# A change to a kernel

A Trainium2 kernel in raw Bass. Each change is traced through the code before it is run; then its result is given, and at the end why.

## The inputs

From the reference program:

~~~python
kernel_name = 'mk_gnn_resnorm_d1_gnn_r32_ce6c53'
~~~

The reference program's inputs, by name, type and shape:

~~~text
x: float32 [3125, 128]
src: int32 [53125]
dst: int32 [53125]
edge_attr_64: float32 [53125, 64]
L0_gnn_u: float32 [1, 4]
L0_gnn_W1: float32 [192, 128]
L0_gnn_b1: float32 [128]
L0_gnn_g1: float32 [128]
L0_gnn_be1: float32 [128]
L0_gnn_W2: float32 [256, 256]
L0_gnn_b2: float32 [256]
L0_gnn_g2: float32 [256]
L0_gnn_be2: float32 [256]
L0_gnn_Wl: float32 [256, 128]
L0_gnn_bl: float32 [128]
~~~

## The kernel

This version passes the check below. Parts that the changes do not touch are left out, as marked.

~~~python
from contextlib import ExitStack
import concourse.bass as bass
from concourse import mybir
F32 = mybir.dt.float32
BF16 = mybir.dt.bfloat16
I32 = mybir.dt.int32
ALU = mybir.AluOpType
ACT = mybir.ActivationFunctionType
AX_X = mybir.AxisListType.X
P = 128
EPS = 1e-5
TINY = 1e-20
TILES = 4
GROUP = TILES * P
U = 4
KEEP = 3
WIN = 64
BEYOND = 64
WIDE = 256
PE_FROM, PE_TO = 1, 19
PE_TILES = 2
PORTIONS = [(0, 7), (7, 14), (14, 21), (21, 25)]
def gnn_kernel(nc, x, src, dst, ea, W1, b1, g1, be1, W2, b2, g2, be2, Wl, bl, out):
    N, F = x.shape
    E, FE = ea.shape
    H2 = W2.shape[1] // P
    NT = 25
    PN = N // NT
    NG = (E + GROUP - 1) // GROUP
    NI = NG // U
    assert F == P and FE * 2 == P and NT * PN == N and NG == NI * U and H2 == 2
    LAST = E - (NG - 1) * GROUP
    LP = LAST // TILES
    LR = LAST - LP * TILES
    PAD = N
    YROWS = 25 * P
    NB = (N + WIDE) // WIDE
    NAGG = NB * WIDE
    assert NAGG >= N + WIN and NI % 2 == 0
    CH = 4 * PN
    CHUNKS = [(c, min(CH, N - c)) for c in range(0, N, CH)]
    NC = len(CHUNKS)
    DVE_MEAN = 2
    DVE_RELU = 6
    BATCH = [(t, min(4, NT - t)) for t in range(0, NT, 4)]
    DVE_NORM = [int(3 <= b < len(BATCH) - 1) for b in range(len(BATCH))]
    POOL_Z = list(range(1, len(BATCH) - 1))
    XLOADS = [BATCH[0:1], BATCH[1:2], BATCH[2:4], BATCH[4:]]
    YSAVES = [BATCH[0:2], BATCH[2:4], BATCH[4:6], BATCH[6:]]
    ytab = nc.dram_tensor("ytab", (YROWS, F), F32, kind="Internal").ap()
    h2x_dram = nc.dram_tensor("h2x_dram", (NT, P, H2 * PN), F32, kind="Internal").ap()
    spill = nc.dram_tensor("spill", (NI, P, TILES * F), F32, kind="Internal").ap()
    rc_dram = nc.dram_tensor("rc_dram", (N,), F32, kind="Internal").ap()
    hot_dram = nc.dram_tensor("hot_dram", (NI, P, U * TILES * WIN), BF16, kind="Internal").ap()
    ctx = ExitStack()
    with ctx:
        def sb(name, shape, dt=F32):
            return ctx.enter_context(nc.sbuf_tensor(name, shape, dt))
        def pb(name, shape):
            return ctx.enter_context(nc.psum_tensor(name, shape, F32))
        def sem(name):
            return ctx.enter_context(nc.semaphore(name))
        GF = TILES * F
# ... lines 64 to 70 left out
        ear = work2[:, 0:2, :]
        eat = work2[:, 2:4, :]
# ... lines 73 to 75 left out
        agg = sb("agg", [P, NAGG])
        cnt = sb("cnt", [P, NAGG])
# ... lines 78 to 80 left out
        ident = sb("ident", [P, P])
        w1x = sb("w1x", [P, F])
        w1e = sb("w1e", [P, 2, F])
# ... lines 84 to 91 left out
        RCN = NI // 2 - 5
        XTP = NT // RCN
        CUTS = [(0, PN // 16 * 16), (PN // 16 * 16, PN)]
        ROWS = [(0, (NG - 1) // 16 * 16), ((NG - 1) // 16 * 16, NG - 1)]
        NODEIN = 16 * ((H2 + len(CUTS)) * (RCN + 1) + 3 + 3 * H2)
        TAB = 16 * (len(CUTS) * len(YSAVES) + 1)
# ... lines 98 to 102 left out
        def tail(n):
            nonlocal at
            at -= n
            return res[:, at:at + n]
# ... lines 107 to 123 left out
        def head(n):
            nonlocal near
            near += n
            return res[:, near - n:near]
# ... lines 128 to 140 left out
        mv3 = head(NT * 2)
        rs3 = head(NT)
        nm3 = head(NT)
        colh = head(16)
        mv2 = head(2 * H2)
        assert H2 * N + NT * F + (H2 + H2 + 1) * P <= 9 * KEEP * GF and near <= (NI - 3) * KEEP * GF
        w2x = agg[:, 0:H2 * P]
        h2x = agg[:, H2 * P:H2 * P + H2 * PN]
        hot012 = agg[:, GF:GF + 21 * PE_TILES * P // 2].bitcast(BF16).rearrange("p (t e) -> p t e", t=21)
        assert H2 * P + H2 * PN <= GF and PORTIONS[-1] == (21, NT) and len(PORTIONS) == U
        def node_hot(t):
            return hot012[0:PN, t, :] if t < 21 else hot3[0:PN, t - 21, :]
        assert NT == NI - 1 and all((i + 1) * KEEP * GF <= NI * KEEP * GF - N + i * PN for i in range(NT))
        psT = [pb(f"psT{i}", [P, 512]) for i in range(2)]
        psH = [pb(f"psH{i}", [P, GF]) for i in range(2)]
        psC = [pb(f"psC{i}", [P, GF]) for i in range(2)]
        psS = pb("psS", [P, 512])
        psX = pb("psX", [P, 512])
        psA = [psH[0], psH[1], psC[0], psC[1]]
        psG = psC[1][:, 0:PE_TILES * F]
        negu = psX[:, 0:F].unsqueeze(1).broadcast_to([P, TILES, F])
        BANK = [psT[0], psT[1], psS] + psA
        s_x = [sem(f"x_loaded{k}") for k in range(len(XLOADS))]
        s_w1x = sem("w1x_loaded")
        s_w = sem("w_loaded")
# ... lines 166 to 173 left out
        s_rowt = sem("rows_turned")
        s_idx = sem("indices_ready")
        s_yhi = sem("y_high_part")
        s_ylow = sem("y_low_parts")
# ... lines 178 to 183 left out
        s_xt = sem("xt_ready")
        s_yps = sem("y_psum")
        s_ysb = sem("y_ready")
        s_zr = sem("zeros_ready")
        s_tab = sem("table_written")
        x_out = sem("w2_x_copied")
        x_saved = sem("w2_x_saved")
        ea_loaded = [sem(f"ea_loaded{i}") for i in range(2)]
        ea_turned = sem("ea_turned")
        eat_ready = sem("eat_ready")
        prod_ready = sem("ea_product_ready")
        gathered = [sem(f"gathered{i}") for i in range(U)]
        h_ready = sem("h_ready")
        sq_ready = sem("sq_ready")
        h_summed = sem("h_summed")
        sq_summed = sem("sq_summed")
        s_folded = sem("sums_folded")
        spilled = sem("spilled")
        hotb_ready = sem("hotb_ready")
        cnt_ps = sem("cnt_psum_ready")
        cnt_added = sem("cnt_added")
        s_set = sem("memory_preset")
        s_bn1 = sem("bn1_chain")
        s_sqrt1 = sem("bn1_sqrt")
        s_uin = sem("diag_u_ready")
# ... lines 209 to 261 left out
        def c(i, n=1):
            return col[:, i:i + n]
        def resg(i, q):
            return res[:, bass.ds((i * KEEP + q) * GF, GF)]
        def slot(i, q):
            return resg(i, q) if q < KEEP else away
        def sq_fold(k):
            return sq[:, 0, k * F:(k + 1) * F]
        def tiles(g):
            return g.rearrange("p (j f) -> p j f", j=TILES)
        def gathers_in(i, taken):
            if taken:
                return 16 * (TILES - PE_TILES) * (i + 1) + 16 * PE_TILES * PE_FROM
            if isinstance(i, int) and i < PE_FROM:
                return 16 * TILES * (i + 1)
            return 16 * TILES * (i + 1) - 16 * PE_TILES * (PE_TO - PE_FROM)
        def first(i, q, back_by):
            return isinstance(i, int) and U * i + q < back_by
        def normalise(act, b, zv, zov):
            t0, n = BATCH[b]
            act.wait_ge(s_ln, b + 1)
            for t in range(t0, t0 + n - DVE_NORM[b]):
                act.activation(zov[:, t, :], zv[:, t, :], ACT.Identity, bias=nm3[0:PN, t:t + 1],
                               scale=rs3[0:PN, t:t + 1]).then_inc(s_zo, 1)
        def counts_out(q):
            q.dma_start(cntc[0:PN, :], cnt[0:1, 0:N]).then_inc(s_cc, 16)
        def counts_to_dram(q):
            q.wait_ge(s_rc, 2)
            q.dma_start(rc_dram.rearrange("(p t) -> p t", t=NT), cntc[0:PN, :]).then_inc(s_rcd, 16)
        def counts_back(q):
            q.wait_ge(s_rcd, 16)
            for part in range(2):
                cut = slice(part * NAGG // 2, min(N, (part + 1) * NAGG // 2))
                q.dma_start(cnt[:, cut], rc_dram[cut].partition_broadcast(P)).then_inc(s_rcb, 16)
        def invert_counts(dve):
            dve.wait_ge(s_cc, 16)
            dve.tensor_scalar(cntc[0:PN, :], cntc[0:PN, :], 1.0, None, ALU.max).then_inc(s_rc, 1)
            dve.wait_ge(s_rc, 1)
            dve.reciprocal(cntc[0:PN, :], cntc[0:PN, :]).then_inc(s_rc, 1)
        def general(dve, resg):
# ... lines 302 to 310 left out
            dve.tensor_tensor(loc[:, :, :], loc[:, :, :],
                              psT[0][:, 0:NG].unsqueeze(1).broadcast_to([P, TILES, NG]), ALU.add).then_inc(g_iota, 1)
            with dve.Fori(0, NI) as i:
                for q in range(U):
# ... lines 315 to 321 left out
                    with dve.Fori(0, NB) as b:
# ... lines 323 to 327 left out
                        dve.wait_ge(g_hot, NB * g + b + 1)
                        dve.tensor_scalar(now, now, float(WIDE), None, ALU.add).then_inc(g_iota, 1)
                        dve.wait_ge(g_summed, NB * g + b + 1)
                        a = agg[:, bass.ds(b * WIDE, WIDE)]
                        n = cnt[:, bass.ds(b * WIDE, WIDE)]
                        dve.tensor_tensor(a, a, psH[0][:, 0:WIDE], ALU.add)
                        dve.tensor_tensor(n, n, psH[1][:, 0:WIDE], ALU.add).then_inc(g_added, 1)
                        dve.wait_ge(g_added, NB * g + b + 1)
            none = res[:, NI * KEEP * GF - NAGG:NI * KEEP * GF]
            dve.tensor_scalar(none, cnt[:, :], 0.0, None, ALU.is_equal).then_inc(g_added, 1)
            dve.wait_ge(g_added, NB * NG + 1)
            dve.sem_inc(s_masked, 1)
# ... lines 340 to 346 left out
        def _(sp):
# ... lines 348 to 353 left out
            sp.wait_ge(s_w, 1)
            sp.dma_start(w1e[0:FE, 0, :], W1[F:F + FE, :]).then_inc(s_cols, 16)
            sp.dma_start(w1e[FE:P, 1, :], W1[F:F + FE, :]).then_inc(s_cols, 16)
            sp.dma_start(w2x, W2[0:F, :]).then_inc(s_cols, 16)
            for k, v in ((C_G, g1), (C_BE, be1), (C_B1, b1)):
                sp.dma_start(c(k), v.rearrange("(p a) -> p a", a=1)).then_inc(s_cols, 16)
            sp.wait_ge(s_zr, 1)
            sp.dma_start(ytab[N:YROWS, :], zeros[0:YROWS - N, :]).then_inc(s_tab, 16)
            def load_ea(i, q):
                if not first(i, q, 2):
                    sp.wait_ge(ea_turned, U * i + q - 1)
                s = ea_loaded[q % 2]
                sp.dma_start(ear[:, q % 2, :],
                             ea[bass.ds((i * U + q) * GROUP, GROUP), :].rearrange(
                                 "(p j) f -> p (j f)", j=TILES)).then_inc(s, 16)
# ... lines 369 to 373 left out
            for part in YSAVES:
# ... lines 375 to 377 left out
                for a, b in CUTS:
                    sp.dma_start(yv[a:b, t:t + n, :], ysv[a:b, t:t + n, :]).then_inc(s_tab, 16)
            def load_src(i):
                if not (isinstance(i, int) and i == PE_FROM):
                    sp.wait_ge(src_down, i - PE_FROM)
                    sp.sem_inc(slot_passed, 1)
                sp.dma_start(srcb, src[bass.ds((i * U + U - 1) * GROUP, GROUP)].partition_broadcast(P)
                             ).then_inc(src_loaded, 16)
# ... lines 386 to 400 left out
            for q in range(U - 1):
                load_ea(NI - 1, q)
            sp.wait_ge(ea_turned, NG - 2)
            sp.wait_ge(s_tab, TAB)
            e0 = (NG - 1) * GROUP
            s = ea_loaded[1]
# ... lines 407 to 421 left out
            def load_hot(i, par):
                sp.dma_start((hotb, hotb2)[par][:, :, :].rearrange("p q w -> p (q w)"),
                             hot_dram[bass.ds(i, 1), :, :].rearrange("a p w -> (a p) w")
                             ).then_inc(hot_back[par], 16)
            def load_back(i):
                sp.wait_ge(m_ready, U * i + 1)
                sp.sem_inc(slot_passed, 1)
                sp.wait_ge(reload, 16 * (i + 1))
                sp.sem_inc(slot_passed, 1)
                sp.dma_start(resg(i, 0), spill[bass.ds(i + 1, 1), :, :].rearrange("a p f -> (a p) f")
                             ).then_inc(reload, 16)
            h2v = h2.rearrange("p (h t c) -> p h t c", h=H2, t=NT)
            xnv2 = xn[0:PN, :].rearrange("p (t f) -> p t f", t=NT)
            def load_nodes(k, half):
                for h in range(H2 if half == 0 else 0):
                    sp.dma_start(h2v[:, h, bass.ds(k * XTP, XTP), :],
                                 h2x_dram[bass.ds(k * XTP, XTP), :, h * PN:(h + 1) * PN].rearrange("t p c -> p t c")
                                 ).then_inc(s_nodein, 16)
                if half == 1:
                    for a, b in CUTS:
                        sp.dma_start(xnv2[a:b, bass.ds(k * XTP, XTP), :],
                                     x[bass.ds(k * XTP * PN, XTP * PN), :].rearrange("(t p) f -> p t f", p=PN)[a:b]
                                     ).then_inc(s_nodein, 16)
            def load_rest():
                for h in range(H2):
                    sp.dma_start(h2v[:, h, RCN * XTP:NT, :],
                                 h2x_dram[RCN * XTP:NT, :, h * PN:(h + 1) * PN].rearrange("t p c -> p t c")
                                 ).then_inc(s_nodein, 16)
                for a, b in CUTS:
                    sp.dma_start(xnv2[a:b, RCN * XTP:NT, :],
                                 x[RCN * XTP * PN:N, :].rearrange("(t p) f -> p t f", p=PN)[a:b]).then_inc(s_nodein, 16)
            def load_weights():
                sp.dma_start(w2, W2[F:2 * F, :]).then_inc(s_nodein, 16)
                sp.dma_start(wl.rearrange("p (k c) -> p k c", k=H2), Wl.rearrange("(k p) c -> p k c", k=H2)
                             ).then_inc(s_nodein, 16)
                sp.dma_start(blr[0:PN, :], bl.partition_broadcast(PN)).then_inc(s_nodein, 16)
# ... lines 458 to 464 left out
                def load_step(i, par):
                    sp.wait_ge(hotf_ready, U * (i - 1))
                    sp.sem_inc(slot_passed, 1)
                    load_hot(i, par)
                    load_back(i - 1)
# ... lines 470 to 510 left out
        def _(pool):
            pool.memset(srow.bitcast(I32), PAD)
            pool.memset(drow.bitcast(I32), PAD).then_inc(s_rowset, 1)
            pool.memset(ident[:, :], 0.0).then_inc(s_pool, 1)
            pool.wait_ge(s_pool, 1)
            pool.affine_select(out=ident[:, :], in_=ident[:, :], compare_op=ALU.not_equal, fill=1.0, base=0,
                               pattern=[[-1, P]], channel_multiplier=1).then_inc(s_ident, 1)
            pool.memset(zeros, 0.0).then_inc(s_zr, 1)
            pool.iota(iota[:, :], [[1, WIN]], base=0, channel_multiplier=0,
                      allow_small_or_imprecise_dtypes=True)
            pool.memset(onesb[:, :], 1.0)
            pool.memset(ones[:, :], 1.0)
            pool.memset(epsc[:, :], EPS)
            pool.iota(down, [[0, 1]], base=0, channel_multiplier=-NT, allow_small_or_imprecise_dtypes=True)
            pool.memset(cnt[:, :], 0.0)
            pool.drain().then_inc(s_set, 1)
            pool.wait_ge(s_tab, TAB)
            pool.wait_ge(s_idx, 1)
            def gather(i, q):
                g = U * i + q
                if g >= U:
                    pool.wait_ge(h_ready, g - U + 1)
                if q == KEEP and i:
                    pool.wait_ge(spilled, 16 * i)
                    pool.wait_ge(sq_ready, g - U + 1)
                    pool.wait_ge(h_summed, g - U + 1)
                if i == NI - 1 and q == 0:
                    pool.wait_ge(cnt_ps, NT)
                rows = res[:, (i * KEEP + q) * GF:(i * KEEP + q + 1) * GF] if q < KEEP else away
                for j in range(TILES - PE_TILES if q == U - 1 and PE_FROM <= i < PE_TO else TILES):
                    pool.indirect_dma_start(
                        rows[:, j * F:(j + 1) * F], None, ytab,
                        bass.IndirectOffsetOnAxis(ap=srci[:, j, g:g + 1], axis=0)
                    ).then_inc(gathered[q], 16)
            for i in range(NI):
                for q in range(U):
                    gather(i, q)
            def add_window(i, q):
                g = U * i + q
                base = nc.values_load(basei[0:1, bass.ds(g, 1)], engines=(mybir.EngineType.Pool,), min_val=0,
                                      max_val=N, skip_runtime_bounds_check_because="dst holds node numbers")
                pool.wait_ge(wsum_ready, g + 1)
                if not first(i, q, 1):
                    pool.wait_ge(agg_added, g)
                w = agg[:, bass.ds(base, WIN)]
                pool.tensor_tensor(w, w, wsum[:, q, :], ALU.add).then_inc(agg_added, 1)
            wide = pool.value_load(rowi[0:1, 0:1], min_val=0, max_val=N)
            pool.wait_ge(agg_set, 2)
            pool.tensor_scalar(agg[:, :], agg[:, :], c(C_U), -1.0, ALU.mult, ALU.mult).then_inc(agg_set, 1)
            pool.wait_ge(agg_set, 3)
            with pool.If(wide < WIN):
# ... lines 562 to 575 left out
            pool.wait_ge(s_nodein, NODEIN)
            pool.tensor_scalar(nbl[0:PN, :], blr[0:PN, :], -1.0, None, ALU.mult).then_inc(s_bl, 1)
            for t in range(NT):
                rows = xn[0:PN, t * F:(t + 1) * F]
# ... lines 580 to 588 left out
        def _(pe):
            pe.wait_ge(s_ident, 1)
            def turn_lists():
                pe.wait_ge(s_rowf, 2)
                for k, r in enumerate((srowf, drowf)):
                    rv = r[0:NG, :].rearrange("g (p j) -> g j p", j=TILES)
                    for j in range(TILES):
                        last = pe.transpose((psS, psX)[k][:, j * NG:(j + 1) * NG], rv[:, j, :], ident[0:NG, 0:NG])
                    last.then_inc(s_rowt, 1)
                pe.transpose(psT[0][0:1, 0:NG], rowst[0:NG, 0:1], ident[0:NG, 0:NG])
                pe.transpose(psT[1][0:1, 0:NG], rowst[0:NG, 2:3], ident[0:NG, 0:NG]).then_inc(s_rowt, 1)
            xv = xn0[0:PN, :].rearrange("p (t f) -> p t f", t=NT)
            xtv = xt0.rearrange("f (p t) -> f t p", t=NT)
            def turn_x(b):
                t0, n = BATCH[b]
                pe.wait_ge(s_x[next(k for k, part in enumerate(XLOADS) if BATCH[b] in part)], 16 * len(CUTS))
                if b >= 2:
                    pe.wait_ge(s_xt, b - 1)
                for t in range(n):
                    last = pe.transpose(psC[b % 2][:, t * PN:(t + 1) * PN], xv[:, t0 + t, :], ident[0:PN, 0:PN])
                last.then_inc(s_xps, 1)
            LISTS = len(BATCH) - 1
            turn_x(0)
            for b, (t0, n) in enumerate(BATCH):
# ... lines 613 to 624 left out
                last.then_inc(s_yps, 1)
            pe.wait_ge(s_idx, 1)
            pe.wait_ge(s_set, 1)
            pe.wait_ge(s_wsgn, 2)
            def take_rows(i, q):
                n = U * (i - PE_FROM) + q
                if q == 0:
                    pe.wait_ge(rows_out, i - PE_FROM + 1)
                pe.wait_ge(nodes_hot, n + 1)
                for t in range(*PORTIONS[q]):
                    for a in range(PE_TILES):
                        for k in range(3):
                            last = pe.matmul(psG[:, a * F:(a + 1) * F], node_hot(t)[:, a * P:(a + 1) * P],
                                             ypart[0:PN, k, t, :], start=(t == 0 and a == 0 and k == 0), stop=False)
                last.then_inc(nodes_used, 1)
            def product(i, q, taking):
                g = U * i + q
                onto_rows = taking and q == U - 1
                pe.wait_ge(ea_loaded[q % 2], 16 * (2 * i + q // 2 + 1) if not (isinstance(i, int) and g == NG - 1)
                           else 16 * (2 * i + q // 2 + 4))
                if not first(i, q, 2):
                    pe.wait_ge(eat_ready, g - 1)
                for b in range(2):
                    last = pe.transpose(psT[q % 2][:, b * P:(b + 1) * P], ear[:, q % 2, b * P:(b + 1) * P], ident[:, :])
                last.then_inc(ea_turned, 1)
                if onto_rows:
                    take_rows(i, q)
                pe.wait_ge(eat_ready, g + 1)
                if not first(i, q, 2):
                    pe.wait_ge(h_ready, g - 1)
                for b in range(2):
                    last = pe.matmul(psG if onto_rows and b else psH[q % 2][:, b * 2 * F:(b + 1) * 2 * F],
                                     eat[:, q % 2, b * P:(b + 1) * P], w1e[:, :, :].rearrange("p a f -> p (a f)"),
                                     start=not (onto_rows and b), stop=True)
                last.then_inc(prod_ready, 1)
            def counts(i):
                turned_out = not (isinstance(i, int) and i == NI - 1)
                pe.wait_ge(hotb_ready, U * (i + 1))
                if not (isinstance(i, int) and i == 0):
                    pe.wait_ge(cnt_added, U * i)
                for q in range(U):
                    for j in range(TILES):
                        last = pe.matmul(psC[0][:, q * WIN:(q + 1) * WIN], onesb[:, :], hotb[:, q, j * WIN:(j + 1) * WIN],
                                  start=(j == 0), stop=(j == TILES - 1))
                for h in range(H2 if turned_out else 0):
                    last = pe.matmul(psC[0][:, U * WIN + h * PN:U * WIN + (h + 1) * PN], w2x[:, h * P:(h + 1) * P],
                              xt0[:, bass.ds(i * PN, PN)], start=True, stop=True)
                last.then_inc(cnt_ps, 1)
            def edge_step(i, taking):
                for q in range(U):
                    product(i, q, taking)
                    if taking and q < U - 1:
                        take_rows(i, q)
                counts(i)
            pe.sem_inc(nodes_used, U)
            edge_step(0, False)
            pe.wait_ge(s_ylow, 2)
            with pe.Fori(PE_FROM, PE_TO) as i:
                edge_step(i, True)
            with pe.Fori(PE_TO, NI - 1) as i:
                edge_step(i, False)
            edge_step(NI - 1, False)
            for k in range(2):
                pe.wait_ge(s_folded, k + 1)
                last = pe.matmul(psT[0][:, k:k + 1], sq_fold(k), ones[:, :], start=True, stop=True)
            last.then_inc(s_folded, 1)
            pe.wait_ge(s_uin, 1)
            pe.matmul(psX[:, 0:F], work[:, 3, F:2 * F], work[:, 3, 0:F], start=True, stop=True).then_inc(s_ups, 1)
            wide = pe.value_load(rowi[0:1, 0:1], min_val=0, max_val=N)
            def window_sum(i, q):
                g = U * i + q
                pe.wait_ge(m_ready, g + 1)
                pe.wait_ge(hotf_ready, g + 1)
                if not first(i, q, 4):
                    pe.wait_ge(wsum_ready, g - 3)
                for j in range(TILES):
                    n = min(WIN + BEYOND, (TILES - j) * WIN)
                    last = pe.matmul(psA[q][:, 0:n], mx[:, q, j * F:(j + 1) * F], hotf[:, q, j * WIN:j * WIN + n],
                                     start=(j == 0), stop=(j == TILES - 1))
                last.then_inc(summed, 1)
# ... lines 705 to 711 left out
            with pe.Else():
                pe.wait_ge(g_base, 1)
                pe.matmul(psT[0][:, 0:NG], work[0:1, 3, F:2 * F], work[0:1, 2, 0:NG], start=True,
                          stop=True).then_inc(g_base, 1)
                with pe.Fori(0, NG) as g:
                    with pe.Fori(0, NB) as b:
# ... lines 718 to 732 left out
            for k, (n, h) in enumerate(prods):
                c0, cw = CHUNKS[n]
                if n < DVE_MEAN:
                    pe.wait_ge(s_mean, n + 1)
                else:
                    pe.wait_ge(s_meanp, n + 1 - DVE_MEAN)
                if k >= len(BANK):
                    pe.wait_ge(s_h2, k - len(BANK) + 1)
                pe.matmul(BANK[k % len(BANK)][:, 0:cw], w2[:, h * P:(h + 1) * P], agg[:, c0:c0 + cw], start=True,
                          stop=True).then_inc(s_h2ps, 1)
            pe.wait_ge(s_h2, len(prods))
            for b, (t0, n) in enumerate(BATCH):
                pe.wait_ge(s_h2r, b + 1 if b < DVE_RELU else H2 * (b + 1) - DVE_RELU)
                pe.wait_ge(s_h2rd, min(b + 1, DVE_RELU))
                if b >= 4:
                    pe.wait_ge(s_relu, b - 3)
                for t in range(n):
                    o = BANK[b % 4][0:PN, t * F:(t + 1) * F]
                    for h in range(H2):
                        n0 = h * N + (t0 + t) * PN
                        last = pe.matmul(o, h2r[:, n0:n0 + PN], wl[:, h * F:(h + 1) * F], start=(h == 0),
                                         stop=(h == H2 - 1))
                last.then_inc(s_ops, 1)
        @block.scalar
        def _(act):
            act.dma_start(w1x[:, :], W1[0:F, :]).then_inc(s_w1x, 16)
            act.dma_start(gbc, g1.partition_broadcast(P)).then_inc(s_w1x, 16)
            act.wait_ge(s_rowset, 1)
            for r, d in ((srow, src), (drow, dst)):
                for a, b in ROWS:
                    act.dma_start(r[a:b, :].bitcast(I32),
                                  d[a * GROUP:b * GROUP].rearrange("(g e) -> g e", e=GROUP)).then_inc(s_rows, 16)
                act.dma_start(r[NG - 1:NG, 0:LAST].bitcast(I32),
                              d[(NG - 1) * GROUP:E].rearrange("(g e) -> g e", g=1)).then_inc(s_rows, 16)
            for b, (t, n) in enumerate(BATCH):
                act.wait_ge(s_yps, b + 1)
                act.activation(ysb[0:PN, t * F:(t + n) * F], psH[b % 2][0:PN, 0:n * F], ACT.Copy).then_inc(s_ysb, 1)
            act.wait_ge(s_ysb, len(BATCH))
            act.activation(ypart[0:PN, 0, :, :].rearrange("p t f -> p (t f)"), ysb[0:PN, :], ACT.Copy
                           ).then_inc(s_yhi, 1)
            def turned(i, q):
                g = U * i + q
                act.wait_ge(ea_turned, g + 1)
                if not first(i, q, 2):
                    act.wait_ge(prod_ready, g - 1)
                act.activation(eat[:, q % 2, :], psT[q % 2][:, 0:2 * P], ACT.Copy).then_inc(eat_ready, 1)
            def squares(i, q):
                g = U * i + q
                act.wait_ge(h_ready, g + 1)
                if q == KEEP:
                    act.dma_start(spill[bass.ds(i, 1), :, :].rearrange("a p f -> (a p) f"), away).then_inc(spilled, 16)
                elif q == KEEP - 1:
                    act.wait_ge(hotb_ready, U * i + U)
                    act.dma_start(hot_dram[bass.ds(i, 1), :, :].rearrange("a p w -> (a p) w"),
                                  hotb[:, :, :].rearrange("p q w -> p (q w)")).then_inc(hot_saved, 16)
                if not first(i, q, 2):
                    act.wait_ge(sq_summed, g - 1)
                act.activation(sq[:, q % 2, :], slot(i, q), ACT.Square).then_inc(sq_ready, 1)
            def x_product_out(i):
                act.wait_ge(cnt_ps, i + 1)
                if not (isinstance(i, int) and i == 0):
                    act.wait_ge(x_saved, 16 * i)
                act.activation(h2x, psC[0][:, U * WIN:U * WIN + H2 * PN], ACT.Copy).then_inc(x_out, 1)
                act.wait_ge(x_out, i + 1)
                act.dma_start(h2x_dram[bass.ds(i, 1), :, :].rearrange("a p c -> (a p) c"), h2x).then_inc(x_saved, 16)
            def less_partition(i):
                act.wait_ge(src_loaded, 16 * (i - PE_FROM + 1))
                if not (isinstance(i, int) and i == PE_FROM):
                    act.wait_ge(nodes_hot, U * (i - PE_FROM))
                act.activation(srcd.rearrange("p (j e) -> p j e", j=PE_TILES),
                               srcb.rearrange("p (e j) -> p j e", j=TILES)[:, TILES - PE_TILES:TILES, :],
                               ACT.Identity, bias=down).then_inc(src_down, 1)
            def rows_taken(i):
                act.wait_ge(prod_ready, U * (i + 1))
                act.wait_ge(spilled, 16 * i)
                act.wait_ge(h_summed, U * i)
                act.activation(away[:, GF - PE_TILES * F:GF], psG, ACT.Copy).then_inc(rows_out, 1)
            def edge_step(i, taken, spread):
                for q in range(U):
                    if taken and q == U - 1:
                        rows_taken(i)
                    if q < U - 1:
                        turned(i, q + 1)
                    elif not (isinstance(i, int) and i == NI - 1):
                        turned(i + 1, 0)
                    if q == 0 and not (isinstance(i, int) and i == 0):
                        x_product_out(i - 1)
                    if isinstance(i, int) and U * i + q == 0:
                        act.wait_ge(s_ylow, 1)
                        act.activation(ypart[0:PN, 1, :, :].rearrange("p t f -> p (t f)"), xn0[0:PN, :], ACT.Copy
                                       ).then_inc(s_yhi, 1)
                    squares(i, q)
                    if q == 1 and spread:
                        less_partition(i + 1)
            act.wait_ge(s_idx, 1)
            turned(0, 0)
            act.sem_inc(rows_out, 1)
            edge_step(0, False, True)
            act.wait_ge(s_tab, TAB)
            with act.Fori(PE_FROM, PE_TO - 1) as i:
                edge_step(i, True, True)
            edge_step(PE_TO - 1, True, False)
            with act.Fori(PE_TO, NI - 1) as i:
                edge_step(i, False, False)
            edge_step(NI - 1, False, False)
            act.wait_ge(s_bn1, 4)
            act.activation(c(C_SD), c(C_V), ACT.Sqrt).then_inc(s_sqrt1, 1)
            wide = act.value_load(rowi[0:1, 0:1], min_val=0, max_val=N)
            def hot_rows(i, q, par, uses):
                g = U * i + q
                if q == 0:
                    act.wait_ge(hot_back[par], 16 * uses)
                if not first(i, q, 4):
                    act.wait_ge(summed, g - 3)
                act.activation(hotf[:, q, :], (hotb, hotb2)[par][:, q, :], ACT.Copy).then_inc(hotf_ready, 1)
            def window_out(i, q):
                g = U * i + q
                act.wait_ge(summed, g + 1)
                if not first(i, q, 4):
                    act.wait_ge(agg_added, g - 3)
                act.activation(wsum[:, q, :], psA[q][:, 0:WIN], ACT.Copy).then_inc(wsum_ready, 1)
            def spread_step(i, par, uses):
                for q in range(U):
                    hot_rows(i, q, par, uses)
                    if q >= 2:
                        window_out(i, q - 2)
                    elif not (isinstance(i, int) and i == 0):
                        window_out(i - 1, q + 2)
            act.wait_ge(prod_ready, NG)
            with act.If(wide < WIN):
                for par in range(2):
# ... lines 864 to 884 left out
            def relu(n):
                c0, cw = CHUNKS[n]
                for h in range(H2 if n >= DVE_RELU else 1):
                    act.activation(h2r[:, h * N + c0:h * N + c0 + cw], h2[:, h * N + c0:h * N + c0 + cw], ACT.Relu,
                                   bias=colh[:, 12 + h:13 + h], scale=colh[:, 10 + h:11 + h]).then_inc(s_h2r, 1)
# ... lines 890 to 894 left out
                               ).then_inc(s_sqrt3, 1)
                if b >= 1:
                    normalise(act, b - 1, zv, zov)
            normalise(act, len(BATCH) - 1, zv, zov)
        @block.vector
        def _(dve):
            chain = [0]
            def link(ins):
                chain[0] += 1
                ins.then_inc(s_dv, 1)
                dve.wait_ge(s_dv, chain[0])
            dve.memset(w1e[:, :, :], 0.0).then_inc(s_w, 1)
            dve.wait_ge(s_w1x, 32)
            link(dve.tensor_scalar(sgn, gbc, 0.0, 2.0, ALU.is_ge, ALU.mult))
            link(dve.tensor_scalar(sgn, sgn, -1.0, None, ALU.add))
            dve.tensor_tensor(w1x[:, :], w1x[:, :], sgn, ALU.mult).then_inc(s_wsgn, 1)
            xtv = xt0.rearrange("f (p t) -> f t p", t=NT)
            def turned_x(b):
                t0, n = BATCH[b]
                dve.wait_ge(s_xps, b + 1)
                dve.tensor_copy(xtv[:, t0:t0 + n, :], psC[b % 2][:, 0:n * PN].rearrange("f (t p) -> f t p", t=n)
                                ).then_inc(s_xt, 1)
            turned_x(0)
            turned_x(1)
            dve.wait_ge(s_rows, 96)
            dve.tensor_copy(srowf[0:NG, :], srow[0:NG, :].bitcast(I32))
            link(dve.tensor_copy(drowf[0:NG, :], drow[0:NG, :].bitcast(I32)))
            turned_x(2)
            dve.tensor_reduce(rowst[0:NG, 0:1], drowf[0:NG, :], AX_X, ALU.min)
            turned_x(3)
            link(dve.tensor_reduce(rowst[0:NG, 1:2], drowf[0:NG, :], AX_X, ALU.max))
            turned_x(4)
            dve.tensor_scalar(drowf[0:NG, :], drowf[0:NG, :], rowst[0:NG, 0:1], None, ALU.subtract).then_inc(s_rowf, 1)
            dve.tensor_tensor(rowst[0:NG, 2:3], rowst[0:NG, 1:2], rowst[0:NG, 0:1], ALU.subtract).then_inc(s_rowf, 1)
            for b in range(5, len(BATCH)):
# ... lines 930 to 939 left out
            link(dve.tensor_copy(basei[0:1, :], psT[0][0:1, 0:NG]))
            dve.memset(col[:, C_M:C_M + 1], 0.0).then_inc(s_idx, 1)
            def onehot_b(i, q):
                g = U * i + q
                if q == 0 and not (isinstance(i, int) and i == 0):
                    dve.wait_ge(cnt_ps, i)
                    dve.wait_ge(hot_saved, 16 * i)
                dve.tensor_tensor(hotb[:, q, :].rearrange("p (j w) -> p j w", j=TILES),
                                  iota[:, :].unsqueeze(1).broadcast_to([P, TILES, WIN]),
                                  loc[:, :, bass.ds(g, 1)].broadcast_to([P, TILES, WIN]), ALU.is_equal).then_inc(hotb_ready, 1)
            def add_counts(i):
                dve.wait_ge(cnt_ps, i + 1)
                if not (isinstance(i, int) and i == NI - 1):
                    dve.wait_ge(x_out, i + 1)
                for q in range(U):
                    g = U * i + q
                    base = dve.value_load(basei[0:1, bass.ds(g, 1)], min_val=0, max_val=N)
                    if not first(i, q, 1):
                        dve.wait_ge(cnt_added, g)
                    w = cnt[:, bass.ds(base, WIN)]
                    dve.tensor_tensor(w, w, psC[0][:, q * WIN:(q + 1) * WIN], ALU.add).then_inc(cnt_added, 1)
            def make_h(i, q, taken):
                g = U * i + q
                n = (TILES - PE_TILES if taken and q == U - 1 else TILES) * F
                dve.wait_ge(prod_ready, g + 1)
                dve.wait_ge(gathered[q], gathers_in(i, taken) if q == U - 1 else 64 * (i + 1))
                if n < GF:
                    dve.wait_ge(rows_out, i - PE_FROM + 2)
                dve.tensor_tensor(slot(i, q)[:, 0:n], psH[q % 2][:, 0:n], slot(i, q)[:, 0:n], ALU.add
                                  ).then_inc(h_ready, 1)
            def node_onehots(i, q):
                n = U * (i - PE_FROM) + q
                if q == 0:
                    dve.wait_ge(src_down, i - PE_FROM + 1)
                dve.wait_ge(nodes_used, n + 1)
                for t in range(*PORTIONS[q]):
                    last = dve.tensor_scalar(node_hot(t), srcd[0:PN, :], float(t), None, ALU.is_equal)
                last.then_inc(nodes_hot, 1)
            def sum_h(i, q):
                g = U * i + q
                dve.wait_ge(h_ready, g + 1)
                if not first(i, q, 1):
                    dve.wait_ge(h_summed, g)
                dve.tensor_tensor(psS[:, :], slot(i, q), psS[:, :], ALU.add).then_inc(h_summed, 1)
            def sum_sq(i, q):
                g = U * i + q
                dve.wait_ge(sq_ready, g + 1)
                if not first(i, q, 1):
                    dve.wait_ge(sq_summed, g)
                dve.tensor_tensor(psX[:, :], sq[:, q % 2, :], psX[:, :], ALU.add).then_inc(sq_summed, 1)
            def fold(k, ps):
                dve.tensor_reduce(sq_fold(k), ps[:, :].rearrange("p (j f) -> p f j", j=TILES), AX_X, ALU.add
                                  ).then_inc(s_folded, 1)
            def low_part(k):
                dve.wait_ge(s_yhi, k + 1)
                dve.tensor_tensor((xn0[0:PN, :], ypart[0:PN, 2, :, :].rearrange("p t f -> p (t f)"))[k],
                                  (ysb, xn0)[k][0:PN, :], ypart[0:PN, k, :, :].rearrange("p t f -> p (t f)"),
                                  ALU.subtract).then_inc(s_ylow, 1)
            def edge_step(i, taken, taking_on):
                for q in range(U):
                    make_h(i, q, taken)
                    if isinstance(i, int) and U * i + q == 0:
                        low_part(1)
                    if taken and q < 2:
                        node_onehots(i, q + 2)
                    elif taking_on and q >= 2:
                        node_onehots(i + 1, q - 2)
                    if q < U - 1:
                        onehot_b(i, q + 1)
                    elif not (isinstance(i, int) and i == NI - 1):
                        onehot_b(i + 1, 0)
                    sum_h(i, q)
                    if q == 1 and not (isinstance(i, int) and i == 0):
                        add_counts(i - 1)
                    if isinstance(i, int) and U * i + q == NG - 1:
                        dve.wait_ge(h_summed, NG)
                        dve.wait_ge(sq_summed, NG - 1)
                        fold(0, psS)
                    sum_sq(i, q)
                if isinstance(i, int) and i == NI - 1:
                    add_counts(i)
            dve.wait_ge(s_set, 1)
            dve.wait_ge(s_idx, 1)
            link(dve.tensor_scalar(c(C_AG), c(C_G), 0.0, 2.0, ALU.is_ge, ALU.mult))
            link(dve.tensor_scalar(c(C_AG), c(C_AG), -1.0, None, ALU.add))
            link(dve.tensor_tensor(c(C_B1), c(C_B1), c(C_AG), ALU.mult))
            link(dve.tensor_tensor(c(C_AG), c(C_G), c(C_AG), ALU.mult))
# ... lines 1027 to 1040 left out
            def mark_edgeless(half):
                if half == 0:
                    dve.wait_ge(x_saved, 16 * NT)
                cut = slice(half * NAGG // 2, (half + 1) * NAGG // 2)
                dve.tensor_scalar(agg[:, cut], cnt[:, cut], 0.0, None, ALU.is_equal).then_inc(agg_set, 1)
            dve.wait_ge(cnt_added, NG)
            dve.wait_ge(sq_summed, NG)
            fold(1, psX)
            mark_edgeless(0)
            def bn(ins):
                bnc[0] += 1
                ins.then_inc(s_bn1, 1)
                dve.wait_ge(s_bn1, bnc[0])
# ... lines 1054 to 1071 left out
            def maxes(i, q):
                g = U * i + q
                if not first(i, q, 4):
                    dve.wait_ge(summed, g - 3)
                if q < KEEP:
                    hin = resg(i, q)
                else:
                    dve.wait_ge(reload, 16 * (i + 1))
                    hin = back if isinstance(i, int) and i == 0 else resg(i - 1, 0)
                dve.tensor_tensor(tiles(mx[:, q, :]), tiles(hin), negu, ALU.max).then_inc(m_ready, 1)
            def sum_step(i):
                for q in range(U):
                    maxes(i, q)
# ... lines 1085 to 1093 left out
            dve.wait_ge(s_nodein, NODEIN)
            dve.tensor_scalar(w2, w2, c(C_S), None, ALU.mult).then_inc(s_w2s, 1)
            dve.wait_ge(sums_over, 1)
            dve.wait_ge(s_rcb, 32)
# ... lines 1098 to 1118 left out
            def b2n(ins):
                bn2[0] += 1
                ins.then_inc(s_bn2, 1)
                dve.wait_ge(s_bn2, bn2[0])
# ... lines 1123 to 1136 left out
            for k in range(DVE_RELU + 1):
                for part, n in ((0, k), (1, k - 1)):
# ... lines 1139 to 1145 left out
                    else:
                        dve.wait_ge(s_h2n, n + 1)
                        dve.tensor_scalar(h2r[:, N + c0:N + c0 + cw], hc, 0.0, None, ALU.max).then_inc(s_h2rd, 1)
            zv = z[0:PN, :].rearrange("p (t f) -> p t f", t=NT)
            b3 = bs3[0:PN, :].rearrange("p (t s) -> p t s", s=6)
            m3 = mv3[0:PN, :].rearrange("p (t s) -> p t s", s=2)
            def out_max(b):
                t0, n = BATCH[b]
                dve.wait_ge(s_ops, b + 1)
                dve.tensor_tensor(zv[:, t0:t0 + n, :],
                                  BANK[b % 4][0:PN, 0:n * F].rearrange("p (t f) -> p t f", t=n),
                                  nbl[0:PN, :].unsqueeze(1).broadcast_to([PN, n, F]), ALU.max).then_inc(s_relu, 1)
                if b not in POOL_Z:
                    zb = z[0:PN, t0 * F:(t0 + n) * F]
                    dve.wait_ge(s_relu, b + 1)
                    dve.tensor_tensor(zb, zb, xn[0:PN, t0 * F:(t0 + n) * F], ALU.add).then_inc(s_zd, 1)
            def row_stats(b):
                t0, n = BATCH[b]
                if b in POOL_Z:
                    dve.wait_ge(s_z, POOL_Z.index(b) + 1)
                else:
                    dve.wait_ge(s_zd, b + 1 - sum(k < b for k in POOL_Z))
                for t in range(t0, t0 + n):
                    ins = dve.bn_stats(b3[:, t, :], zv[:, t, :])
                ins.then_inc(s_rst, 1)
            def join_stats(b):
                t0, n = BATCH[b]
                dve.wait_ge(s_rst, b + 1)
                for t in range(t0, t0 + n):
                    ins = dve.bn_aggr(m3[:, t, :], b3[:, t, :])
                ins.then_inc(s_rag, 1)
            def rstd(b):
                t0, n = BATCH[b]
                dve.wait_ge(s_sqrt3, b + 1)
                dve.reciprocal(rs3[0:PN, t0:t0 + n], rs3[0:PN, t0:t0 + n]).then_inc(s_rs, 1)
            def shift(b):
                t0, n = BATCH[b]
                dve.wait_ge(s_rs, b + 1)
                dve.scalar_tensor_tensor(out=nm3[0:PN, t0:t0 + n], in0=m3[:, t0:t0 + n, 0], scalar=-1.0,
                                         in1=rs3[0:PN, t0:t0 + n], op0=ALU.mult, op1=ALU.mult).then_inc(s_ln, 1)
            zov = zo[0:PN, :].rearrange("p (t f) -> p t f", t=NT)
            def norm_last(b):
                t = sum(BATCH[b]) - 1
                if DVE_NORM[b]:
                    dve.wait_ge(s_ln, b + 1)
                    dve.tensor_scalar(zov[:, t, :], zv[:, t, :], rs3[0:PN, t:t + 1], nm3[0:PN, t:t + 1], ALU.mult,
                                      ALU.add).then_inc(s_zod, 1)
            dve.wait_ge(s_bl, 2)
            NBT = len(BATCH)
# ... lines 1195 to 1202 left out
_INS = ['x', 'src', 'dst', 'edge_attr_64', 'L0_gnn_W1', 'L0_gnn_b1', 'L0_gnn_g1', 'L0_gnn_be1', 'L0_gnn_W2',
        'L0_gnn_b2', 'L0_gnn_g2', 'L0_gnn_be2', 'L0_gnn_Wl', 'L0_gnn_bl']
def kernel(**inputs):
# ... lines 1206 to 1210 left out
    for name in _INS:
        a = np.ascontiguousarray(inputs[name])
        arrays[f"in_{name}"] = a
        args.append(nc.dram_tensor(f"in_{name}", a.shape, mybir.dt.from_np(a.dtype), kind="ExternalInput").ap())
    shape = inputs['x'].shape
    args.append(nc.dram_tensor("out_dram", shape, F32, kind="ExternalOutput").ap())
# ... lines 1217 to 1220 left out
~~~

## The check

Each version is built for the chip and then run in the instruction-level simulator with its race detector on. The run must end, and the outputs must be finite and agree with the reference within bounds. A version can fail by a data race, a semaphore race, a deadlock, NaN or inf, wrong values, a read of memory that it has not written, or a refusal by the build. The simulator fills memory that was never written with NaN and refuses most reads of bytes that still belong to an earlier tile. The race detector takes semaphore waits and drains, with what follows from them, as order. Queue order serves between TensorE's matmuls and transposes, except in the row-tile case below; on another engine it does not order a compute instruction's write after an earlier compute instruction's read, whatever the distance. It also counts as data races, when nothing orders them, two engines on one PSUM bank and 32-partition quadrant, reads included; two matmuls from different row tiles of one tiling mode into one bank and quadrant; and two Pool instructions in which different Q7 cores both read or both write the same 16 partitions, the cores being counted from each operand's start partition. A wait on an engine's compute instruction covers its earlier compute instructions. Most reads of SBUF or PSUM bytes last written under another tensor's name are refused, padding included.

## Change 1, to the kernel above

~~~diff
--- before.py
+++ after.py
@@ -20,6 +20,7 @@
 PE_FROM, PE_TO = 1, 19
 PE_TILES = 2
 PORTIONS = [(0, 7), (7, 14), (14, 21), (21, 25)]
+EARLY = 3
 def gnn_kernel(nc, x, src, dst, ea, W1, b1, g1, be1, W2, b2, g2, be2, Wl, bl, out):
     N, F = x.shape
     E, FE = ea.shape
@@ -150,6 +151,9 @@
         assert H2 * P + H2 * PN <= GF and PORTIONS[-1] == (21, NT) and len(PORTIONS) == U
         def node_hot(t):
             return hot012[0:PN, t, :] if t < 21 else hot3[0:PN, t - 21, :]
+        assert H2 * P + H2 * PN <= GF
+        xgt = [agg[:, (1 + k) * GF:(2 + k) * GF] for k in range(2)]
+        srci0 = agg[:, 3 * GF:3 * GF + EARLY * TILES].bitcast(I32).rearrange("p (g j) -> p g j", g=EARLY)
         assert NT == NI - 1 and all((i + 1) * KEEP * GF <= NI * KEEP * GF - N + i * PN for i in range(NT))
         psT = [pb(f"psT{i}", [P, 512]) for i in range(2)]
         psH = [pb(f"psH{i}", [P, GF]) for i in range(2)]
@@ -193,6 +197,10 @@
         eat_ready = sem("eat_ready")
         prod_ready = sem("ea_product_ready")
         gathered = [sem(f"gathered{i}") for i in range(U)]
+        s_src0 = sem("first_sources_loaded")
+        x_gathered = [sem(f"x_rows_gathered{i}") for i in range(EARLY)]
+        xg_turned = sem("x_rows_turned")
+        xg_copied = sem("x_rows_copied")
         h_ready = sem("h_ready")
         sq_ready = sem("sq_ready")
         h_summed = sem("h_summed")
@@ -522,13 +530,17 @@
             pool.memset(ones[:, :], 1.0)
             pool.memset(epsc[:, :], EPS)
             pool.iota(down, [[0, 1]], base=0, channel_multiplier=-NT, allow_small_or_imprecise_dtypes=True)
-            pool.memset(cnt[:, :], 0.0)
             pool.drain().then_inc(s_set, 1)
-            pool.wait_ge(s_tab, TAB)
-            pool.wait_ge(s_idx, 1)
+            def gather_x(q):
+                rows = slot(0, q)
+                for j in range(TILES):
+                    pool.indirect_dma_start(
+                        rows[:, j * F:(j + 1) * F], None, x,
+                        bass.IndirectOffsetOnAxis(ap=srci0[:, q, j:j + 1], axis=0)
+                    ).then_inc(x_gathered[q], 16)
             def gather(i, q):
                 g = U * i + q
-                if g >= U:
+                if i >= 2:
                     pool.wait_ge(h_ready, g - U + 1)
                 if q == KEEP and i:
                     pool.wait_ge(spilled, 16 * i)
@@ -542,8 +554,13 @@
                         rows[:, j * F:(j + 1) * F], None, ytab,
                         bass.IndirectOffsetOnAxis(ap=srci[:, j, g:g + 1], axis=0)
                     ).then_inc(gathered[q], 16)
+            pool.wait_ge(s_src0, 16)
+            for q in range(EARLY):
+                gather_x(q)
+            pool.wait_ge(s_tab, TAB)
+            pool.wait_ge(s_idx, 1)
             for i in range(NI):
-                for q in range(U):
+                for q in range(EARLY if i == 0 else 0, U):
                     gather(i, q)
             def add_window(i, q):
                 g = U * i + q
@@ -654,8 +671,36 @@
                     pe.wait_ge(h_ready, g - 1)
                 for b in range(2):
                     last = pe.matmul(psG if onto_rows and b else psH[q % 2][:, b * 2 * F:(b + 1) * 2 * F],
-                                     eat[:, q % 2, b * P:(b + 1) * P], w1e[:, :, :].rearrange("p a f -> p (a f)"),
-                                     start=not (onto_rows and b), stop=True)
+                              eat[:, q % 2, b * P:(b + 1) * P], w1e[:, :, :].rearrange("p a f -> p (a f)"),
+                              start=not (onto_rows and b), stop=True)
+                last.then_inc(prod_ready, 1)
+            def turn_first(q):
+                pe.wait_ge(ea_loaded[q % 2], 16 * (q // 2 + 1))
+                if q >= 2:
+                    pe.wait_ge(eat_ready, q - 1)
+                for b in range(2):
+                    last = pe.transpose(psT[q % 2][:, b * P:(b + 1) * P], ear[:, q % 2, b * P:(b + 1) * P], ident[:, :])
+                last.then_inc(ea_turned, 1)
+                if q < EARLY:
+                    pe.wait_ge(x_gathered[q], 64)
+                    if q >= 2:
+                        pe.wait_ge(xg_copied, q - 1)
+                    for j in range(TILES):
+                        last = pe.transpose(psC[q % 2][:, j * P:(j + 1) * P], slot(0, q)[:, j * F:(j + 1) * F],
+                                            ident[:, :])
+                    last.then_inc(xg_turned, 1)
+            def product_first(q):
+                pe.wait_ge(eat_ready, q + 1)
+                if q >= 2:
+                    pe.wait_ge(h_ready, q - 1)
+                for b in range(2):
+                    last = pe.matmul(psH[q % 2][:, b * 2 * F:(b + 1) * 2 * F], eat[:, q % 2, b * P:(b + 1) * P],
+                                     w1e[:, :, :].rearrange("p a f -> p (a f)"), start=(b == 0), stop=(q >= EARLY and b == 1))
+                if q < EARLY:
+                    pe.wait_ge(xg_copied, q + 1)
+                    for j in range(TILES):
+                        last = pe.matmul(psH[q % 2][:, j * F:(j + 1) * F], xgt[q % 2][:, j * P:(j + 1) * P], w1x[:, :],
+                                         start=False, stop=(j == TILES - 1))
                 last.then_inc(prod_ready, 1)
             def counts(i):
                 turned_out = not (isinstance(i, int) and i == NI - 1)
@@ -677,7 +722,12 @@
                         take_rows(i, q)
                 counts(i)
             pe.sem_inc(nodes_used, U)
-            edge_step(0, False)
+            turn_first(0)
+            for q in range(U):
+                if q < U - 1:
+                    turn_first(q + 1)
+                product_first(q)
+            counts(0)
             pe.wait_ge(s_ylow, 2)
             with pe.Fori(PE_FROM, PE_TO) as i:
                 edge_step(i, True)
@@ -755,6 +805,7 @@
                 last.then_inc(s_ops, 1)
         @block.scalar
         def _(act):
+            act.dma_start(srci0, src[0:EARLY * GROUP].rearrange("(g p j) -> p g j", p=P, j=TILES)).then_inc(s_src0, 16)
             act.dma_start(w1x[:, :], W1[0:F, :]).then_inc(s_w1x, 16)
             act.dma_start(gbc, g1.partition_broadcast(P)).then_inc(s_w1x, 16)
             act.wait_ge(s_rowset, 1)
@@ -776,6 +827,11 @@
                 if not first(i, q, 2):
                     act.wait_ge(prod_ready, g - 1)
                 act.activation(eat[:, q % 2, :], psT[q % 2][:, 0:2 * P], ACT.Copy).then_inc(eat_ready, 1)
+            def x_rows_out(q):
+                act.wait_ge(xg_turned, q + 1)
+                if q >= 2:
+                    act.wait_ge(prod_ready, q - 1)
+                act.activation(xgt[q % 2], psC[q % 2][:, :], ACT.Copy).then_inc(xg_copied, 1)
             def squares(i, q):
                 g = U * i + q
                 act.wait_ge(h_ready, g + 1)
@@ -813,11 +869,13 @@
                         rows_taken(i)
                     if q < U - 1:
                         turned(i, q + 1)
+                        if isinstance(i, int) and i == 0 and q + 1 < EARLY:
+                            x_rows_out(q + 1)
                     elif not (isinstance(i, int) and i == NI - 1):
                         turned(i + 1, 0)
                     if q == 0 and not (isinstance(i, int) and i == 0):
                         x_product_out(i - 1)
-                    if isinstance(i, int) and U * i + q == 0:
+                    if isinstance(i, int) and U * i + q == U - 1:
                         act.wait_ge(s_ylow, 1)
                         act.activation(ypart[0:PN, 1, :, :].rearrange("p t f -> p (t f)"), xn0[0:PN, :], ACT.Copy
                                        ).then_inc(s_yhi, 1)
@@ -826,6 +884,7 @@
                         less_partition(i + 1)
             act.wait_ge(s_idx, 1)
             turned(0, 0)
+            x_rows_out(0)
             act.sem_inc(rows_out, 1)
             edge_step(0, False, True)
             act.wait_ge(s_tab, TAB)
@@ -904,6 +963,7 @@
                 ins.then_inc(s_dv, 1)
                 dve.wait_ge(s_dv, chain[0])
             dve.memset(w1e[:, :, :], 0.0).then_inc(s_w, 1)
+            dve.memset(cnt[:, :], 0.0)
             dve.wait_ge(s_w1x, 32)
             link(dve.tensor_scalar(sgn, gbc, 0.0, 2.0, ALU.is_ge, ALU.mult))
             link(dve.tensor_scalar(sgn, sgn, -1.0, None, ALU.add))
@@ -962,7 +1022,10 @@
                 g = U * i + q
                 n = (TILES - PE_TILES if taken and q == U - 1 else TILES) * F
                 dve.wait_ge(prod_ready, g + 1)
-                dve.wait_ge(gathered[q], gathers_in(i, taken) if q == U - 1 else 64 * (i + 1))
+                if isinstance(i, int) and i == 0 and q < EARLY:
+                    dve.tensor_copy(slot(i, q), psH[q % 2][:, :]).then_inc(h_ready, 1)
+                    return
+                dve.wait_ge(gathered[q], 64 * i if q < EARLY else gathers_in(i, taken))
                 if n < GF:
                     dve.wait_ge(rows_out, i - PE_FROM + 2)
                 dve.tensor_tensor(slot(i, q)[:, 0:n], psH[q % 2][:, 0:n], slot(i, q)[:, 0:n], ALU.add
@@ -998,7 +1061,7 @@
             def edge_step(i, taken, taking_on):
                 for q in range(U):
                     make_h(i, q, taken)
-                    if isinstance(i, int) and U * i + q == 0:
+                    if isinstance(i, int) and U * i + q == U - 1:
                         low_part(1)
                     if taken and q < 2:
                         node_onehots(i, q + 2)
~~~

### Trace

1. The diff, hunk by hunk.
- `EARLY = 3` is a new constant.
- `xgt` = agg columns 512..1535 in two halves; `srci0` = agg columns 1536..1547 as I32.
- New semaphores: `s_src0`, `x_gathered[0..2]`, `xg_turned`, `xg_copied`.
- Pool: the `cnt` memset goes; `gather_x(q)` gathers rows of `x` into `slot(0, q)` ahead of `s_tab`; the guard `g >= U` becomes `i >= 2`; table gathers for i = 0 keep only q = 3.
- PE: `product` is only re-indented; `turn_first`, `product_first` replace `edge_step(0, False)` and use psT, psC, psH, `xgt`, `w1x`.
- ACT: DMA of `srci0`; `x_rows_out(q)` copies psC to `xgt`; the `ypart[...,1,...]` copy moves from `U * i + q == 0` to `== U - 1`.
- DVE: memset of `cnt`; `make_h(0, q<3)` copies psH and returns, other waits become `64 * i` for q < 3; `low_part(1)` moves from g = 0 to g = 3.

2. Does `xgt` collide with other tenants of agg? `w2x` and `h2x` end by 512, by the assert. `hot012` covers 512..3199, so it overlaps both `xgt` and `srci0`. The first writer is DVE `node_onehots(1, 0)` at q = 2 of step 0, with t = 0..6, columns 512..1407. It follows `make_h(0, 2)`, whose `dve.wait_ge(prod_ready, 3)` covers the last PE read of `xgt[0]` and, earlier on PE, of `xgt[1]`. Closed.

3. Is `srci0` still being read when overwritten? t = 7..13 covers columns 1408..2303 at q = 3. PE's `pe.wait_ge(x_gathered[q], 64)` for q = 2 precedes prod_ready 3, and its earlier waits covered q = 0, 1. Each semaphore has its four DMAs and the full 64, as the Trainium skill's DMA page asks. The index bytes are written by the ACT DMA and awaited with `s_src0` 16. Closed.

4. psC in the first step. `turn_first(2)` rewrites psC[0] after `xg_copied` >= 1, the ACT copy of q = 0. `counts(0)` writes psC[0] after PE waited `xg_copied` 3. The end of the preamble's psC use lies partly in omitted lines. Closed as far as printed.

5. Accumulation in psH. `start=(b == 0)` clears the bank's bits, so the b = 1 matmul onto columns 256..511 overwrites, and the four `w1x` matmuls with `start=False` find bits set and add. This matches the rule in the Trainium skill's PSUM page. Stationary `xgt` is x transposed, giving rows times `w1x`. `w1x` and `w1e` are awaited through `s_wsgn` 2 ahead of the call. Reuse for q = 2 waits `h_ready` 1. Closed.

6. `slot(0, q)` under DVE's `tensor_copy`: prod_ready q+1 comes after PE's transposes of that slot. `gather(1, q)` without the `h_ready` wait writes other rows for q < 3. For `away` it still waits `spilled` 16, `sq_ready` 4, `h_summed` 4, all past `make_h(0, 3)`. Whether preamble aliases of `res` meet columns 0..1535 depends on omitted lines. The printed `tail` allocates downward from the far end.

7. Counts of `gathered`. For q < 3, i = 1 waits 64, matching one batch of four. For q = 3, i = 0 waits `gathers_in(0, False)` = 64, matching `gather(0, 3)`. Closed.

8. `cnt` memset on DVE: a later `link` wait on `s_dv` covers it before `add_counts`. Closed.

9. Progress of step 0, q = 0..2.
- ACT: `turned(0,0)`, `x_rows_out(0)`, then q = 0: `turned(0,1)`, `x_rows_out(1)`, `squares(0,0)`.
- PE: `turn_first(0)`, `turn_first(1)`, `product_first(0)` (eat_ready 1, xg_copied 1), giving prod_ready 1.
- DVE: `make_h(0,0)` gives h_ready 1.
- ACT q = 1: `turned(0,2)` needs ea_turned 3 and prod_ready 1; `x_rows_out(2)` needs xg_turned 3. Both are available.
- ACT q = 2: `turned(0,3)` needs ea_turned 4, given by `turn_first(3)`, which needs eat_ready 2. Fine.

Step 0 therefore gets as far as q = 3.

10. Does the moved ACT copy at q = 3 still come before something it feeds? In `edge_step(0, False, True)` at q = 3, the branch is `elif not (isinstance(i, int) and i == NI - 1): turned(i + 1, 0)`. That is `turned(1, 0)`, with g = 4: `act.wait_ge(ea_turned, g + 1)`, so ea_turned >= 5. Only after it comes `if isinstance(i, int) and U * i + q == U - 1:` with the copy that increments `s_yhi` to 2.

11. Who raises ea_turned to 5? The increments are one per `turn_first(0..3)`, total 4, and one per `product`. The fifth is `product(1, 0)` in `with pe.Fori(PE_FROM, PE_TO)`. Ahead of that loop stands `pe.wait_ge(s_ylow, 2)`.

12. Who raises s_ylow to 2? `low_part(k)` increments once for each of k = 0, 1. `low_part(1)`, at DVE step 0, q = 3, begins with `dve.wait_ge(s_yhi, 2)`. The first `s_yhi` increment is the copy of `ysb` into part 0. The second is the ACT copy of step 10, which stands behind `turned(1, 0)`.

The circle is: ACT waits for ea_turned 5 from PE; PE waits for s_ylow 2 from DVE; DVE waits for s_yhi 2 from ACT, placed after ACT's own wait.

13. Could it be escaped? In the version before, the copy stood at q = 0 behind `turned(0, 1)`, needing ea_turned 2, which PE gives before its `s_ylow` wait. That room is now gone. The omitted PE lines 613 to 624 lie in the x/y batch loop that ends in `s_yps`. A stray ea_turned increment there would upset `turned(0, 0)` and SP's `load_ea` counts, so none is expected. Each engine runs its stream in order, so ACT cannot pass the wait. Timing plays no part.

14. Weighing. The aliases in agg, the psH accumulation and the gather counts close on printed lines; the early write into `res` is only partly visible. The three-engine circle is reached on every schedule at the end of step 0, before any output is written. The forecast is a hang with ACT at `ea_turned >= 5`, PE at `s_ylow >= 2` and DVE at `s_yhi >= 2`.

Verdict before the run: it deadlocks (chance of passing: 3 in 100).

### Result

The version deadlocked.

~~~text
DeadlockException: Deadlock detected!
simulate(): machine quiescent with 13 timeline(s) still parked — deadlock:
  Core 0: PE waits for DVE, DVE waits for ACT, ACT waits for PE.
  The program has branches, so an instruction said to be still to come may never run.
  Core 0: PE is stuck at I-2369 (RegisterMove, just after kernel.py:715): y_low_parts (Sem117) is 1 and must be >= 2. DVE I-3678 (TensorTensor, kernel.py:1058) would add 1, but DVE is stuck at it.
  Core 0: DVE is stuck at I-3678 (TensorTensor, kernel.py:1058): y_high_part (Sem116) is 1 and must be >= 2. ACT I-3068 (Activation, kernel.py:880) would add 1, but comes 2 instructions after I-3065, where ACT is stuck.
  Core 0: ACT is stuck at I-3065 (EventSemap
~~~

## Trying a fix

Steps 10 to 12 found this fault. PE lacks y_low_parts 2 ahead of its loop, DVE I-3678 lacks y_high_part 2, and ACT, stuck at I-3065, is two instructions short of I-3068, the copy. The text is cut there. The copy must precede `turned(1, 0)`; q = U - 2 does that in one line.

~~~diff
--- before.py
+++ after.py
@@ -876,5 +876,5 @@
                     if q == 0 and not (isinstance(i, int) and i == 0):
                         x_product_out(i - 1)
-                    if isinstance(i, int) and U * i + q == U - 1:
+                    if isinstance(i, int) and U * i + q == U - 2:
                         act.wait_ge(s_ylow, 1)
                         act.activation(ypart[0:PN, 1, :, :].rearrange("p t f -> p (t f)"), xn0[0:PN, :], ACT.Copy
~~~

The copy now follows `turned(0, 3)`, which needs ea_turned 4 and prod_ready 2; PE gives both before its loop. `s_ylow` already stood at 1, so `s_yhi` reaches 2, `low_part(1)` runs after `make_h(0, 3)`, and PE enters the loop. No count changes. The risk is a fault hidden until now: the preamble's use of `psC`, or an alias of `res` or `agg`, in left-out lines. The printed hand-overs close, so a pass is likely. Chance of passing: 85 in 100.

The patched version passed the check.

The pass confirms that the copy placed after `turned(0, 3)` lets PE, DVE and ACT all proceed, and the check found no fault behind the deadlock; the patched version was not run on a chip. The patch cures the fault and adds no wait. It gives up one q of the change's delay: the copy now precedes `squares(0, 2)`. By the code, q = U - 1 with the copy ahead of `turned(i + 1, 0)` would also break the circle; that was not run.

## Why change 1 failed

An engine does not pass its own unmet wait; the code and the message show this. Before the change the copy stood at q = 0 behind `turned(0, 1)`, whose `ea_turned` 2 PE raises without needing `s_ylow`. That placing kept the look-ahead into the next step out of the way. The Trainium skill's page on hangs lists unsatisfiable semaphore waits as a cause, so a chip would hang as well.

The trace in hindsight. Steps 10 to 12 decided it, and they hold. Step 13's "none is expected" was a guess about left-out PE lines, and step 12 took the call of `low_part(0)` from lines not printed. The result settles both for this purpose, since `y_low_parts` stood at 1 and the machine did park. Steps 4 and 6 rested partly on left-out lines about earlier tenants of psC and `res`, step 5 on a second `s_wsgn` increment that is not printed, and steps 2 and 3 on DVE's call of `edge_step` for step 0, which is not printed either. The pass of the patched version, which keeps those accesses, answers them in the simulator only.

To carry over. When a producing instruction is moved later, list the waits it now stands behind on its own engine, including look-ahead calls for the next step, and check whether their increments lie beyond a wait that this producer must feed, directly or through another engine.
